# A change to a kernel

A Trainium2 kernel in raw Bass. Each change is traced through the code before it is run; then its result is given, and at the end why.

## The inputs

From the reference program:

~~~python
kernel_name = 'mk_early_fusion_d1_tok_img1024_r4_8b0485'
~~~

The reference program's inputs, by name, type and shape:

~~~text
x: float32 [4, 512, 256, 4]
txt: float32 [4, 512, 256]
L0_tok_weight: float32 [256, 4]
L0_tok_weighted_sum: float32 [256, 256]
L0_attn_Wq: float32 [256, 1024]
L0_attn_Wk: float32 [256, 1024]
L0_attn_Wv: float32 [256, 1024]
L0_attn_Wg: float32 [256, 1024]
L0_attn_bg: float32 [1024]
L0_attn_Wo: float32 [1024, 256]
L0_ffn_wqkv: float32 [2, 256, 1536]
L0_ffn_q_scale: float32 [2, 64]
L0_ffn_k_scale: float32 [2, 64]
L0_ffn_wo: float32 [2, 512, 256]
L0_ffn_ln_g: float32 [2, 256]
L0_ffn_ln_b: float32 [2, 256]
L0_ffn_w1: float32 [2, 256, 1364]
L0_ffn_b1: float32 [2, 1364]
L0_ffn_w2: float32 [2, 682, 256]
L0_ffn_b2: float32 [2, 256]
~~~

## The kernel

This version passes the check below. Parts that the changes do not touch are left out, as marked.

~~~python
import concourse.bass as bass
from concourse import mybir
from contextlib import ExitStack
F32 = mybir.dt.float32
F32R = mybir.dt.float32r
BF16 = mybir.dt.bfloat16
I32 = mybir.dt.int32
ALU = mybir.AluOpType
ACT = mybir.ActivationFunctionType
AX = mybir.AxisListType
P = 128
B, N, D = 4, 1024, 256
# ... lines 13 to 17 left out
HEADS, DH = 16, 64
INNER = HEADS * DH
PAIRS = HEADS // 2
LH = 8
LINNER = LH * DH
LPAIRS = LH // 2
# ... lines 24 to 31 left out
MASKED = -1.0e37
LOWEST = -3.0e38
RSQRT_SEED = float(0x5F3759DF)
ROPE_BASE = 10000.0
WINDOW = 128
class Memory:
# ... lines 38 to 47 left out
    def place(self, at, end, *wanted):
        out = []
        for name, shape, dt in wanted:
            size = 2 if dt == BF16 else 4
            for n in shape[1:]:
                size *= n
            out.append(self.nc.alloc_sbuf_tensor_at(name, shape, dt, offset=at))
            at += (size + 31) // 32 * 32
            assert at <= end, (name, at, end)
        return out, at
def f32(ap):
    return ap.bitcast(F32)
class Count:
    def __init__(self, sem, credit):
        self.sem, self.credit = sem, credit
    def after(self, n):
        return self.sem, self.credit + n
    def room(self, n, slots):
        return self.sem, self.credit + n + 1 - slots
class Chain:
    def __init__(self, eng, sem):
        self.eng, self.sem, self.base, self.n = eng, sem, 0, 0
# ... lines 70 to 73 left out
    def mark(self, ins):
        self.n += 1
        ins.then_inc(self.sem, 1)
    def wait(self):
        self.eng.wait_ge(self.sem, self.base + self.n)
# ... lines 79 to 84 left out
def rsqrt(nc, chain, out, tmp, val, steps=3):
    chain(nc.vector.tensor_scalar(out.bitcast(I32), val.bitcast(I32), -0.5, RSQRT_SEED, ALU.mult, ALU.add))
    for _ in range(steps):
# ... lines 88 to 92 left out
class Stats:
    def __init__(self, st, n, groups, mean, rstd, tmp, dev):
        self.st, self.n, self.groups, self.mean, self.rstd, self.tmp, self.dev = st, n, groups, mean, rstd, tmp, dev
# ... lines 96 to 98 left out
    def variance(self, nc, chain):
        n, g = self.n, self.groups
        v = self.st.rearrange("p n (g k) -> p n g k", k=3)
        mean, rstd, tmp, dev = self.mean, self.rstd, self.tmp, self.dev
# ... lines 103 to 113 left out
def tok_phase(nc, s, mem, K, A):
    ps = K.ps
    NC = DP * KC
    JT = NIMG // P
    (xin, xth, xtl), _ = mem.place(mem.x, mem.const,
                                   ("tok_x", [P, JT, D * DP], F32),
                                   ("tok_xT_hi", [P, 2, NC, P], F32R),
                                   ("tok_xT_lo", [P, 2, NC, P], F32R))
    (wh, wl, ws, wrow), _ = mem.place(mem.tail, mem.end,
                                      ("tok_w_hi", [P, NC, D], F32R), ("tok_w_lo", [P, NC, D], F32R),
                                      ("tok_ws", [P, KC, D], F32), ("tok_wrow", [P, D * DP], F32))
    (wraw, bgrest, bgpart), _ = mem.place(mem.wb, mem.wa, ("tok_w_raw", [P, NC, D], F32),
                                          ("tok_bias_rest", [3, INNER], F32), ("tok_bias_part", [3, INNER], BF16))
    assert B == 4 and JT >= KC, "one of the four weight matrices of the attention is split a batch"
    x_t = A.x.rearrange("b (j p) i d -> b j p (i d)", p=P)
    with nc.Block() as block:
        @block.sync
        def _(sp):
            sp.dma_start(K.ident[:], A.ident).then_inc(s.ident.sem, 16)
# ... lines 133 to 135 left out
            with sp.Fori(0, B) as b:
# ... lines 137 to 140 left out
                sp.dma_start(K.H[:, bass.ds(TB * b + JT, TB - JT), :], A.txt.rearrange("b (j p) c -> p (b j) c", p=P)
                             [:, bass.ds((TB - JT) * b, TB - JT), :]).then_inc(s.txt_in.sem, 16)
            sp.wait_ge(*s.txt_in.after(16 * B))
        @block.scalar
        def _(act):
# ... lines 146 to 148 left out
            for d in range(DP):
                act.wait_ge(*s.tok_wraw.after(d + 1))
                w = slice(d * KC, (d + 1) * KC)
                nc.scalar.activation(wh[:, w], wraw[:, w], ACT.Copy).then_inc(s.tok_whi.sem, 1)
            def take(b, j):
                act.wait_ge(*s.tok_mm.after(JT * b + j + 1))
                nc.scalar.activation(K.H[:, bass.ds(TB * b + j, 1), :], ps[:, 4 + j % 2:5 + j % 2, 0:D],
                                     ACT.Copy).then_inc(s.tok_h.sem, 1)
            with act.Fori(0, B) as b:
                for j in range(JT):
                    act.wait_ge(*s.tok_mm.room(JT * b + j, 2))
                    for half in range(2):
                        act.wait_ge(*s.tok_xt.after(2 * (JT * b + j) + half + 1))
                        nc.scalar.activation(xth[:, j % 2, 4 * half:4 * half + 4, :].rearrange("p c t -> p (c t)"),
                                             ps[:, 2 * (j % 2) + half, :], ACT.Copy).then_inc(s.tok_hi.sem, 1)
                    if j:
                        take(b, j - 1)
                    if j >= JT - KC:
                        c = j - (JT - KC)
                        act.wait_ge(*s.attn_w.after(16 * len(K.attn_raw)))
                        nc.scalar.activation(K.attn_wh[:, bass.ds(b, 1), c], K.attn_wraw[:, bass.ds(b, 1), c],
                                             ACT.Copy).then_inc(s.attn_whi.sem, 1)
                take(b, JT - 1)
        @block.vector
        def _(dve):
# ... lines 174 to 176 left out
            dve.wait_ge(*s.ident.after(16))
# ... lines 178 to 197 left out
            for d in range(DP):
                dve.wait_ge(*s.tok_whi.after(d + 1))
                w = slice(d * KC, (d + 1) * KC)
                nc.vector.tensor_tensor(wl[:, w], wraw[:, w], f32(wh[:, w]), ALU.subtract).then_inc(s.tok_wlo.sem, 1)
            with dve.Fori(0, B) as b:
                for j in range(JT):
                    for half in range(2):
                        dve.wait_ge(*s.tok_hi.after(2 * (JT * b + j) + half + 1))
                        nc.vector.tensor_tensor(
# ... lines 207 to 209 left out
                            ALU.subtract).then_inc(s.tok_lo.sem, 1)
# ... lines 211 to 217 left out
        def _(pe):
            pe.wait_ge(*s.ident.after(16))
# ... lines 220 to 249 left out
def attention_phase(nc, s, mem, K, A):
    ps = K.ps
    H = K.H
# ... lines 253 to 259 left out
    (xth, xtl, th, og), _ = mem.place(
        mem.x, mem.const, ("attn_xT_hi", [P, KC, N], F32R), ("attn_xT_lo", [P, KC, N], F32R),
        ("attn_tanh", [P, 2, INNER], F32), ("attn_out", [P, 2, INNER], F32))
    (ks, vs, kv, oth, otl), _ = mem.place(
        mem.wb, mem.wa, ("attn_k", [P, 2, INNER], F32), ("attn_v", [P, 2, PAIRS, VC], F32),
        ("attn_kv", [P, PAIRS, OC], F32), ("attn_oT_hi", [P, PAIRS, P], F32R),
        ("attn_oT_lo", [P, PAIRS, P], F32R))
    (qt, ex, xn, o1, ones, mean, rs, tmp, dev, st, z, zd), _ = mem.place(
        mem.tail, mem.end, ("attn_qT", [P, PAIRS, 2 * P], F32), ("attn_exp", [P, 2, 512], F32),
        ("attn_xn", [P, 2, D], F32), ("attn_o1", [P, 2, 384], F32),
        ("attn_ones", [3, P], BF16), ("attn_mean", [P, TB], F32), ("attn_rstd", [P, TB], F32),
        ("attn_tmp", [P, TB], F32), ("attn_dev", [P, TB, 2], F32), ("attn_stats", [P, TB, 6], F32),
        ("attn_z", [P, 6], F32), ("attn_den", [P, 6], F32))
# ... lines 273 to 278 left out
    with nc.Block() as block:
        @block.sync
        def _(sp):
# ... lines 282 to 287 left out
        def _(pool):
# ... lines 289 to 293 left out
            nc.gpsimd.tensor_tensor(wol[:], woraw[:], f32(woh[:]), ALU.subtract).then_inc(s.attn_wo_lo.sem, 1)
        @block.scalar
        def _(act):
            nc.scalar.activation(woh[:], woraw[:], ACT.Copy).then_inc(s.attn_wo_hi.sem, 1)
            def xt_hi(t_bank, tile, hi_n, full_n):
                act.wait_ge(*s.attn_t_full.after(full_n + 1))
                nc.scalar.activation(xth[:, :, tile * P:(tile + 1) * P],
                                     ps[:, t_bank, 0:D].rearrange("p (c t) -> p c t", c=KC),
                                     ACT.Copy).then_inc(s.attn_t_hi.sem, 1)
# ... lines 303 to 314 left out
            def ot_hi(b, u, which):
                act.wait_ge(*s.attn_t_full.after(t_fill(b, u, 2) if which else t_fill(b, u, -3)))
                for half in range(2):
                    k = 3 * which + half
                    act.wait_ge(*s.attn_t_full.after(t_fill(b, u, k) + 1))
                    nc.scalar.activation(oth[:, 4 * half:4 * half + 4, :].rearrange("p c t -> p (c t)"),
                                         ps[:, 6 + k % 2], ACT.Copy).then_inc(s.attn_t_hi.sem, 1)
            def value(b, j, half):
                act.wait_ge(*s.attn_kv_mm.room(TB * b + j, 2))
                act.wait_ge(*s.attn_b_full.after(AB * b + 2 * j + half + 1))
                nc.scalar.activation(vs[:, j % 2, 4 * half:4 * half + 4, 0:P],
                                     ps[:, 2 + half].rearrange("p (m c) -> p m c", m=4),
                                     ACT.Copy).then_inc(s.attn_b_done.sem, 1)
# ... lines 328 to 361 left out
        def _(dve):
# ... lines 363 to 366 left out
            def normalise(tile, j):
                nc.vector.tensor_scalar(xn[:, j % 2], H[:, tile, :], mean[:, j:j + 1], rs[:, j:j + 1],
                                        ALU.subtract, ALU.mult).then_inc(s.attn_xn.sem, 1)
            def xt_lo(t_bank, tile, hi_n):
                dve.wait_ge(*s.attn_t_hi.after(hi_n + 1))
                cols = slice(tile * P, (tile + 1) * P)
                nc.vector.tensor_tensor(xtl[:, :, cols], ps[:, t_bank, 0:D].rearrange("p (c t) -> p c t", c=KC),
                                        f32(xth[:, :, cols]), ALU.subtract).then_inc(s.attn_t_done.sem, 1)
# ... lines 375 to 385 left out
            def feature(n, at, dst):
# ... lines 387 to 391 left out
                nc.vector.scalar_tensor_tensor(dst, src, 0.0, e, ALU.max, ALU.add).then_inc(s.attn_feat.sem, 1)
            def ot_lo(b, u, which):
                for half in range(2):
                    dve.wait_ge(*s.attn_t_hi.after(t_hi(b, u, 2 * which + half) + 1))
                    m = slice(4 * half, 4 * half + 4)
                    nc.vector.tensor_tensor(otl[:, m, :].rearrange("p c t -> p (c t)"), ps[:, 6 + (3 * which + half) % 2],
                                            f32(oth[:, m, :].rearrange("p c t -> p (c t)")),
                                            ALU.subtract).then_inc(s.attn_t_done.sem, 1)
            def residual(b, u, which):
                dve.wait_ge(*s.attn_t_full.after(t_fill(b, u, 3 * which + 2) + 1))
                tile = H[:, bass.ds(TB * b + 2 * u - 2 + which, 1), :]
                nc.vector.tensor_tensor(tile, ps[:, 6 + which % 2:7 + which % 2, 0:D], tile,
                                        ALU.add).then_inc(s.attn_t_done.sem, 1)
            def gated(b, n, *groups):
                for g in groups:
# ... lines 407 to 418 left out
                    nc.vector.scalar_tensor_tensor(og[:, n % 2, m0 * P:m1 * P], th[:, n % 2, m0 * P:m1 * P], 1.0,
                                                   o1[:, g % 2, 0:w * P], ALU.add, ALU.mult).then_inc(s.attn_o.sem, 1)
# ... lines 421 to 482 left out
        def _(pe):
            def xt(bank, xn_n, slot, fill_n):
# ... lines 485 to 557 left out
            for j in range(TB):
                xt(6 + j % 2, j, j % 2, j)
# ... lines 560 to 564 left out
            with pe.Fori(0, B) as b:
# ... lines 566 to 574 left out
                for u in range(TB // 2 + 1):
# ... lines 576 to 606 left out
                    if u:
                        for w in range(2):
                            xt(6 + w, TB * (b + 1) + 2 * u - 2 + w, w, t_fill(b, u, 6 + w))
                    if u < TB // 2:
                        outputs(b, u, 1, 2)
def wait(eng, count, n):
    if not isinstance(n, int) or n > 0:
        eng.wait_ge(*count.after(n))
def local_phase(nc, s, mem, K, A, layer):
    ps, X, H = K.ps, K.X, K.H
    wh, wl, woh, wol = K.qkv_h, K.qkv_l, K.wo_h, K.wo_l
    LW = KC * 3 * LINNER + LPAIRS * D
# ... lines 619 to 646 stand in the diff
            rebase and rebase(None)
            step(n, n % 2, True, n >= 1, n >= 2, n >= 3)
        with eng.Fori(2, T // 2) as p:
            rebase and rebase(p - 2)
            piece and piece(p - 2)
            for r in range(2):
                step(2 * p + r, r, True, True, True, True)
# ... lines 654 to 656 left out
    with nc.Block() as block:
        @block.sync
        def _(sp):
            sp.dma_start(flags[:], A.flags).then_inc(s.const_in.sem, 16)
# ... lines 661 to 663 left out
            for dst, src in ((cos[:], A.rope_cos), (sin[:], A.rope_sin), (prev[:], A.mask_prev),
                             (mask_o[:, P:2 * P], A.mask_cur), (mask_e[:, 0:P], A.mask_cur),
                             (mask_o[:, 0:P], A.mask_prev), (negs[:], A.negs),
                             (qks[:, 0, :], A.ffn_q_scale[layer:layer + 1].to_broadcast([P, DH])),
                             (qks[:, 1, :], A.ffn_k_scale[layer:layer + 1].to_broadcast([P, DH]))):
                sp.dma_start(dst, src).then_inc(s.const_in.sem, 16)
# ... lines 670 to 672 left out
            with sp.Fori(0, T // 2) as p:
                for r in range(2):
                    sp.wait_ge(*s.y_done.after(2 * p + r + 1))
                    sp.wait_ge(*K.rows_stored[r].after(16 * (layer * T // 2 + p)))
                    sp.dma_start(A.scratch[bass.ds((2 * p + r) * P + 1, P), :].rearrange("(o p) c -> p o c", o=1),
                                 X[:, bass.ds(2 * p + r, 1), P:D]).then_inc(K.rows_stored[r].sem, 16)
            sp.wait_ge(*K.mlp_in.after(16 * len(K.mlp_loads(layer)) * (layer + 1)))
        @block.gpsimd
# ... lines 681 to 699 stand in the diff
                pool.wait_ge(*s.rnorm.after(t + 1))
# ... lines 701 to 716 stand in the diff
                tile = bass.ds(t, 1)
                if layer == 0:
                    return nc.scalar.activation(dst, H[:, tile], ACT.Identity, bias=nmr[:, tile], scale=rs[:, tile])
                return nc.scalar.activation(dst, X[:, tile], ACT.Copy)
            def x_copy(t, r):
                normalise(xc[:, r:r + 1], t).then_inc(s.x_copied.sem, 1)
            def x_hi(t, r):
                wait(act, s.x_t, t + 1)
                nc.scalar.activation(xt[:, r, 0, :].rearrange("p (c w) -> p c w", w=XW)[:, :, 0:P],
                                     ps[:, XT, 0:D].rearrange("p (c w) -> p c w", c=KC),
                                     ACT.Copy).then_inc(s.x_hi.sem, 1)
            def exps(t, pair):
                wait(act, s.masked, 4 * t + pair + 1)
                if pair == 0:
                    wait(act, s.inverted, t)
                for e in range(2):
                    h = 2 * pair + e
                    v = pm[:, pair, e * 2 * P:(e + 1) * 2 * P]
                    last = nc.scalar.activation(v, v, ACT.Exp, bias=nb[:, h:h + 1], scale=-1.0,
                                                accum_out=rsum[:, h:h + 1])
                last.then_inc(s.exped.sem, 1)
            def probs_out(t, pair):
                wait(act, s.p_t, 4 * t + pair + 1)
# ... lines 740 to 748 stand in the diff
                    nc.scalar.activation(vv[:, r], ps[:, V], ACT.Copy).then_inc(s.v_done.sem, 1)
                if a:
                    wait(act, s.qk_full, n + 1)
                    wait(act, s.sq_summed, n)
                    nc.scalar.activation(sq[:], ps[:, QK:QK + 2], ACT.Square).then_inc(s.squared.sem, 1)
                if b:
                    for k, dst in enumerate((qt[:], kt[:, 1 - r])):
                        wait(act, s.qk_t, 2 * (n - 1) + k + 1)
                        nc.scalar.activation(dst.rearrange("p m t -> p (m t)"), ps[:, TQ + k],
                                             ACT.Copy).then_inc(s.qk_done.sem, 1)
                if c:
                    for pair in range(LPAIRS):
                        probs_out(n - 2, pair)
                if a:
                    x_hi(n + 1, 1 - r)
# ... lines 764 to 773 stand in the diff
            def ffn_piece(k):
                act.wait_ge(*K.mlp_in.after(16 * len(K.mlp_loads(layer)) * (layer + 1)))
                piece = bass.ds((FW // SPLITS) * k, FW // SPLITS)
                nc.scalar.activation(K.w_h[:, piece], K.w_raw[:, piece], ACT.Copy).then_inc(s.ffn_hi.sem, 1)
            if layer == 0:
                act.wait_ge(*s.stats.after(1))
            x_copy(0, 0)
            x_copy(1, 1)
            if layer == 0:
                act.wait_ge(*K.local_in.after(16 * len(K.local_loads(layer))))
                for piece in PIECES:
                    nc.scalar.activation(K.local_h[:, piece], K.local_raw[:, piece], ACT.Copy).then_inc(s.w_hi.sem, 1)
# ... lines 786 to 788 left out
        def _(dve):
            chain = Chain(dve, s.dve.sem)
            if layer == 0:
                Stats(K.h_stats[:], T, 2, mean[:], rs[:], tmp32[:], dev[:]).finish(nc, chain)
                nc.vector.scalar_tensor_tensor(nmr[:], mean[:], -1.0, rs[:], ALU.mult,
                                               ALU.mult).then_inc(s.stats.sem, 1)
            def x_lo(t, r):
# ... lines 796 to 801 stand in the diff
            def score(t, h, mask):
                pair, e = h // 2, h % 2
                bank, at = (QK if pair < 2 else TQ) + e, pair % 2 * 2 * P
                last = nc.vector.tensor_tensor_reduce(
                    pm[:, pair, e * 2 * P:(e + 1) * 2 * P], ps[:, bank, at:at + 2 * P],
                    mask[:], -8.0, -LOWEST, ALU.add, ALU.min, nb[:, h:h + 1])
                if e:
# ... lines 809 to 837 stand in the diff
                    wait(dve, s.qk_t, 2 * n)
                    w = bass.ds(n % TB, 1)
                    q = ps[:, QK:QK + 2].rearrange("p a (h d) -> p a h d", d=DH)
                    cw = cos[:, w].rearrange("p o a d -> p a o d").to_broadcast([P, 2, LH, DH])
                    nc.vector.tensor_tensor(t1[:].rearrange("p a (h d) -> p a h d", d=DH), q, cw, ALU.mult)
                    t2v = t2[:].rearrange("p a (h d) -> p a h d", d=DH)
                    for e in range(2):
                        here, there = slice(e * HF, (e + 1) * HF), slice((1 - e) * HF, (2 - e) * HF)
                        sw = sin[:, w, :, here].rearrange("p o a d -> p a o d").to_broadcast([P, 2, LH, HF])
                        last = nc.vector.tensor_tensor(t2v[:, :, :, here], q[:, :, :, there], sw, ALU.mult)
                    last.then_inc(s.turned.sem, 1)
                if d:
                    wait(dve, s.y_full, n - 2)
                    if layer == 0:
                        wait(dve, s.x_kept, n - 2)
# ... lines 853 to 883 stand in the diff
                    nc.vector.tensor_tensor(K.local_l[:, piece], K.local_raw[:, piece], f32(K.local_h[:, piece]),
                                            ALU.subtract).then_inc(s.w_lo.sem, 1)
# ... lines 886 to 891 stand in the diff
                                               qks[:, :, (1 - e) * HF:(2 - e) * HF].unsqueeze(1)
# ... lines 893 to 899 stand in the diff
                    chain.rebase(chain.base + chain.n)
                    return
                if before is None:
                    before = chain.base + chain.n
                else:
                    assert chain.n == PER_PAIR, (chain.n, PER_PAIR)
                chain.rebase(before + PER_PAIR * p)
            schedule(dve, step, rebase)
        @block.tensor
        def _(pe):
            def x_t(t, r):
                wait(pe, s.x_copied, t + 1)
                for c in range(KC):
                    last = nc.tensor.transpose(ps[:, XT, c * P:(c + 1) * P],
                                               xc[:, r, c * P:(c + 1) * P], K.ident[:])
                last.then_inc(s.x_t.sem, 1)
            def project(r, w, bank):
                cols = slice(w * LINNER, (w + 1) * LINNER)
                for c in range(KC):
                    at = XW * c - c
                    last = matmul3(nc, ps[:, bank], xt[:, r, 0, at:at + P], xt[:, r, 1, at:at + P],
                                   wh[:, c, cols], wl[:, c, cols], c == 0, c == KC - 1)
                return last
            def score(half):
                bank = QK if half == 0 else TQ
                for pair in (2 * half, 2 * half + 1):
                    for e in range(2):
                        rows, at = slice(e * DH, (e + 1) * DH), pair % 2 * 2 * P
                        last = nc.tensor.matmul(ps[:, bank + e, at:at + 2 * P], qt[rows, pair, :],
# ... lines 929 to 935 stand in the diff
                last.then_inc(s.p_t.sem, 1)
            def values():
                for pair in range(LPAIRS):
                    for w in range(2):
                        for e in range(2):
                            h = 2 * pair + e
                            last = nc.tensor.matmul(ps[e * DH:(e + 1) * DH, OT, pair * P:(pair + 1) * P],
                                                    vv[:, w, h * DH:(h + 1) * DH],
# ... lines 944 to 955 stand in the diff
                if a:
                    wait(pe, s.turned, n)
                    wait(pe, s.masked, 4 * (n - 1) - 2)
                    project(r, 0, QK)
                    project(r, 1, QK + 1).then_inc(s.qk_full.sem, 1)
                if b:
                    wait(pe, s.rotated, n)
                    wait(pe, s.masked, 4 * (n - 1))
                    for k in range(2):
                        for m in range(LPAIRS):
# ... lines 966 to 975 stand in the diff
                        cols = slice(m * P, (m + 1) * P)
                        last = matmul3(nc, ps[:, OT, 0:D], oth[:, cols], otl[:, cols], woh[:, m, :], wol[:, m, :],
# ... lines 978 to 997 stand in the diff
                        wait(pe, s.turned, n + 1)
                    score(0)
# ... lines 1000 to 1005 stand in the diff
            if layer == 0:
                pe.wait_ge(*s.w_lo.after(len(PIECES)))
            schedule(pe, step)
def mlp_phase(nc, s, mem, K, A, layer, last_layer):
    ps, X = K.ps, K.X
    w1h, w1l, w2h, w2l = K.w1_h, K.w1_l, K.w2_h, K.w2_l
# ... lines 1012 to 1015 left out
    n = f"m{layer}_"
    (sh, hn, hf, nh, nl, gl, uf, uh, ul, xb, st, mean, rs, tmp, dev), _ = mem.place(
        K.mlp_end, mem.end, (n + "shifted", [P, 2, G, P], F32), (n + "hn", [P, G, D], F32),
# ... lines 1019 to 1021 left out
        (n + "mean", [P, G], F32), (n + "rstd", [P, G], F32), (n + "tmp", [P, G], F32), (n + "dev", [P, G, 4], F32))
# ... lines 1023 to 1029 left out
    with nc.Block() as block:
        @block.sync
        def _(sp):
# ... lines 1033 to 1036 left out
            with sp.Fori(0, NG // 2) as p:
                for r in range(2):
# ... lines 1039 to 1043 left out
                    sp.dma_start(sh[:, 1 - r], A.scratch[bass.ds((g + 1) % NG * GT, GT), :]
                                 .rearrange("(j p) c -> p j c", p=P)).then_inc(s.sh_in[1 - r].sem, 16)
            if last_layer:
                out = A.out.rearrange("b (j p) c -> p (b j) c", p=P)
                with sp.Fori(0, NG // 2) as p:
                    for r in range(2):
                        sp.wait_ge(*s.y_done.after(G * (2 * p + r) + G))
                        sp.dma_start(out[:, bass.ds(G * (2 * p + r), G), :], X[:, bass.ds(G * (2 * p + r), G), :]
# ... lines 1052 to 1059 left out
        def _(pool):
            with pool.Fori(0, NG) as g:
                if not last_layer:
                    pool.wait_ge(*s.local_hi.after(g + 1))
                    piece = bass.ds(K.local_piece * g, K.local_piece)
                    nc.gpsimd.tensor_tensor(K.local_l[:, piece], K.local_raw[:, piece], f32(K.local_h[:, piece]),
                                            ALU.subtract)
                tiles = bass.ds(G * g, G)
                pool.wait_ge(*s.y_done.room(G * g + G - 1, G))
                nc.gpsimd.tensor_tensor(xb[:], X[:, tiles], K.b2[:, layer].unsqueeze(1).to_broadcast([P, G, D]),
                                        ALU.add).then_inc(s.based.sem, 1)
                if last_layer:
                    pool.wait_ge(*s.based.after(2 * g + 1))
                    nc.gpsimd.tensor_tensor(xb[:], xb[:], K.H[:, tiles], ALU.add).then_inc(s.based.sem, 1)
        @block.scalar
        def _(act):
            def hidden_hi(c, at):
                act.wait_ge(*s.u.after(at + 1))
                act.wait_ge(*s.w2_done.room(at, 2))
                nc.scalar.activation(uh[rest(c), c % 2], uf[rest(c), c % 2], ACT.Copy).then_inc(s.u_hi.sem, 1)
            def normed_hi(r, count):
                for c in range(KC):
                    act.wait_ge(*s.hf.after(KC * count + c + 1))
                    nc.scalar.activation(nh[:, r, c], hf[:, c], ACT.Copy).then_inc(s.n_hi.sem, 1)
            def group(g, r):
                for c in range(C):
# ... lines 1086 to 1095 left out
                    if c == 2 and not last_layer:
                        act.wait_ge(*K.local_in.after(16 * len(K.local_loads(layer)) * (layer + 2)))
                        piece = bass.ds(K.local_piece * g, K.local_piece)
                        nc.scalar.activation(K.local_h[:, piece], K.local_raw[:, piece],
                                             ACT.Copy).then_inc(s.local_hi.sem, 1)
# ... lines 1101 to 1105 left out
        def _(dve):
# ... lines 1107 to 1118 left out
            def normalise(g, r):
                first = G * (g % NG)
                for j in range(G):
                    nc.vector.tensor_scalar(hn[:, j:j + 1, 0:P], X[:, bass.ds(first + j, 1), 0:P], mean[:, j:j + 1],
                                            rs[:, j:j + 1], ALU.subtract, ALU.mult)
                    last = nc.vector.tensor_scalar(hn[:, j, P:D], sh[:, r, j], mean[:, j:j + 1], rs[:, j:j + 1],
                                                   ALU.subtract, ALU.mult)
                last.then_inc(s.normed.sem, 1)
            def scaled(count):
                for c in range(KC):
                    dve.wait_ge(*s.n_t.after(KC * count + c + 1))
                    nc.vector.tensor_scalar(hf[:, c], ps[:, 6 + c], K.lg[:, layer, c:c + 1], K.lb[:, layer, c:c + 1],
                                            ALU.mult, ALU.add).then_inc(s.hf.sem, 1)
            def normed_lo(r, count):
                for c in range(KC):
                    dve.wait_ge(*s.n_hi.after(KC * count + c + 1))
                    nc.vector.tensor_tensor(nl[:, r, c], hf[:, c], f32(nh[:, r, c]), ALU.subtract).then_inc(s.n_lo.sem, 1)
            def hidden(c, at, between=None):
                bank, rows, col = 2 * (c % 2), rest(c), c if c < HC else 2 * HC
                dve.wait_ge(*s.gelu.after(at + 1))
                nc.vector.scalar_tensor_tensor(uf[rows, c % 2], ps[rows, bank], K.b1[rows, layer, col:col + 1],
                                               gl[rows, c % 2], ALU.add, ALU.mult).then_inc(s.u.sem, 1)
                between and between()
                dve.wait_ge(*s.u_hi.after(at + 1))
                nc.vector.tensor_tensor(ul[rows, c % 2], uf[rows, c % 2], f32(uh[rows, c % 2]),
                                        ALU.subtract).then_inc(s.u_lo.sem, 1)
            def residual(g):
                dve.wait_ge(*s.w2_done.after(C * (g + 1)))
                dve.wait_ge(*s.based.after((2 if last_layer else 1) * (g + 1)))
                for j in range(G):
                    nc.vector.tensor_tensor(X[:, bass.ds(G * g + j, 1)], ps[:, 4 + j // 2:5 + j // 2, j % 2 * D:(j % 2 + 1) * D],
                                            xb[:, j:j + 1], ALU.add).then_inc(s.y_done.sem, 1)
# ... lines 1151 to 1184 left out
        def _(pe):
# ... lines 1186 to 1229 left out
class TokCounts:
    def __init__(self, count):
        self.ident = count("ident")
# ... lines 1233 to 1270 left out
class LocalCounts:
    def __init__(self, count, first):
# ... lines 1273 to 1279 left out
        self.const_in = count("const_in")
# ... lines 1281 to 1283 left out
        self.rnorm = count("rnorm")
        self.rotated = count("rotated")
        self.set = count("set")
        self.ffn_hi = count("ffn_hi")
        self.x_t = count("x_t")
        self.x_hi = count("x_hi")
# ... lines 1290 to 1299 stand in the diff
        self.squared = count("squared")
        self.v_full = count("v_full")
        self.o_full = count("o_full")
        self.v_done = count("v_done")
        self.qk_done = count("qk_done")
        self.dve = count("dve")
        self.x_copied = count("x_copied")
        self.x_done = count("x_done")
        self.scored = count("scored")
# ... lines 1309 to 1315 stand in the diff
        self.y_done = count("y_done", 4)
        self.based = count("based")
        self.local_hi = count("local_hi")
        self.u = count("u", 2)
        self.w2_done = count("w2_done", 2)
        self.u_hi = count("u_hi")
# ... lines 1322 to 1333 left out
class Arrays:
    def __init__(self, aps, out, scratch):
# ... lines 1336 to 1352 left out
        self.flags = aps["flags"]
        self.ident = aps["ident"]
        self.mask_cur = aps["mask_cur"]
        self.mask_prev = aps["mask_prev"]
        self.negs = aps["negs"]
# ... lines 1358 to 1363 left out
def build(nc, names, aps, out):
    mem = Memory(nc)
    ctx = ExitStack()
    with ctx:
        credited = []
        def count(name, credit=0):
            c = Count(ctx.enter_context(nc.semaphore("s_" + name)), credit)
            if credit:
                credited.append(c)
            return c
        K = Kept()
        tok_s, attention_s = TokCounts(count), AttentionCounts(count)
        local_s = [LocalCounts(lambda name, credit=0: count(f"l{layer}_{name}", credit), layer == 0) for layer in range(2)]
        mlp_s = [MlpCounts(lambda name, credit=0: count(f"m{layer}_{name}", credit)) for layer in range(2)]
        A = Arrays(dict(zip(names, aps)), out,
                   nc.dram_tensor("shifted", [N * B + 1, P], F32, kind="Internal").ap())
        K.ps = ctx.enter_context(nc.psum_tensor("ps", [P, 8, 512], F32))
        (K.H, K.X), _ = mem.place(mem.h, mem.const, ("h", [P, T, D], F32), ("x", [P, T, D], F32))
        (K.ident, K.b1, K.b2, K.lg, K.lb, K.zrow, K.attn_bgrows, K.h_stats), _ = mem.place(
            mem.const, mem.wb, ("ident", [P, P], F32),
# ... lines 1384 to 1387 left out
        (K.attn_wh, K.attn_wl, K.attn_woh, K.attn_wol), _ = mem.place(
            mem.wa, mem.tail, ("attn_w_hi", [P, 4, KC, INNER], F32R), ("attn_w_lo", [P, 4, KC, INNER], F32R),
            ("attn_wo_hi", [P, PAIRS, D], F32R), ("attn_wo_lo", [P, PAIRS, D], F32R))
        (K.attn_wraw,), at = mem.place(mem.wa + 4 * KC * INNER * 4, mem.tail, ("attn_w_raw", [P, 4, KC, INNER], F32))
        (K.attn_woraw,), _ = mem.place(at + PAIRS * D * 4, mem.tail, ("attn_wo_raw", [P, PAIRS, D], F32))
        K.attn_raw = [(K.attn_wraw[:, n], w.rearrange("(c p) n -> p c n", p=P))
                      for n, w in enumerate((A.attn_Wq, A.attn_Wk, A.attn_Wv, A.attn_Wg))]
        K.attn_raw.append((K.attn_woraw[:], A.attn_Wo.rearrange("(m p) n -> p m n", p=P)))
        K.attn_bias = A.attn_bg.rearrange("(a n) -> a n", a=1).to_broadcast([3, INNER])
        F = HC * P
        K.ffn_consts = [(K.b2[:], A.ffn_b2.rearrange("(a l) n -> a l n", a=1).to_broadcast([P, 2, D]))]
        for layer in range(2):
# ... lines 1400 to 1408 left out
        (K.local_h, K.local_l), _ = mem.place(mem.wb, mem.wa, ("local_w_hi", [P, LW], F32R), ("local_w_lo", [P, LW], F32R))
        (K.local_raw,), _ = mem.place(mem.wb + LW * 4, mem.wa, ("local_w_raw", [P, LW], F32))
        K.qkv_h, K.qkv_l, K.qkv_raw = (w[:, 0:QW].rearrange("p (c n) -> p c n", c=KC)
                                       for w in (K.local_h, K.local_l, K.local_raw))
        K.wo_h, K.wo_l, K.wo_raw = (w[:, QW:LW].rearrange("p (m n) -> p m n", n=D)
                                    for w in (K.local_h, K.local_l, K.local_raw))
        K.local_piece = LW // (T // 4)
        (K.w_h, K.w_l), K.mlp_end = mem.place(mem.wa, mem.tail, ("ffn_w_hi", [P, FW], F32R), ("ffn_w_lo", [P, FW], F32R))
        (K.w_raw,), _ = mem.place(mem.wa + FW * 4, mem.tail, ("ffn_w_raw", [P, FW], F32))
# ... lines 1418 to 1421 left out
        K.w1_h, K.w1_l, K.w1_raw = w1_of(K.w_h), w1_of(K.w_l), w1_of(K.w_raw)
        K.w2_h, K.w2_l, K.w2_raw = w2_of(K.w_h), w2_of(K.w_l), w2_of(K.w_raw)
# ... lines 1424 to 1434 left out
        K.local_loads, K.mlp_loads = local_loads, mlp_loads
        K.local_in, K.mlp_in = count("local_in"), count("mlp_in")
        K.rows_stored = [count(f"rows_stored{r}", 16) for r in range(2)]
        with nc.Block() as block:
            @block.gpsimd
            def _(pool):
# ... lines 1441 to 1444 left out
        for layer in range(2):
            local_phase(nc, local_s[layer], mem, K, A, layer)
            mlp_phase(nc, mlp_s[layer], mem, K, A, layer, layer == 1)
def arrays(inputs):
# ... lines 1449 to 1460 left out
    cos = np.stack([both(c * scale, c * scale), both(c / scale, c / scale)], 1)
    sin = np.stack([both(-sn * scale, sn * scale), both(-sn / scale, sn / scale)], 1)
# ... lines 1463 to 1468 left out
    out["flags"] = np.tile(np.where(first, 0.0, 1.0).astype(np.float32), (P, 1))
    out["negs"] = np.tile(np.where(first, MASKED, 0.0).astype(np.float32), (P, 1))
# ... lines 1471 to 1483 left out
~~~

## The check

Each version is built for the chip and then run in the instruction-level simulator with its race detector on. The run must end, and the outputs must be finite and agree with the reference within bounds. A version can fail by a data race, a semaphore race, a deadlock, NaN or inf, wrong values, a read of memory that it has not written, or a refusal by the build. The simulator fills memory that was never written with NaN and refuses most reads of bytes that still belong to an earlier tile.

## Change 1, to the kernel above

~~~diff
--- before.py
+++ after.py
@@ -619,28 +619,28 @@
     PIECES = [slice(i, i + LW // 4) for i in range(0, LW, LW // 4)]
     XW = P + 2
     HF = DH // 2
-    (idle, one, xc, xt, sq, t1, t2, qt, kt, vv, pm, pt, on, spread, oth, otl, cos, sin, mask_e, mask_o, prev, flags, negs, qks,
-     ss, rn, tmp, nb, rsum, rinv, mean, rs, nmr, tmp32, dev), _ = mem.place(
+    (idle, xc, xt, sq, t1, t2, qt, kt, vv, pm, pt, oth, otl, cos, sin, mask_e, mask_o, prev, flags, negs, qks,
+     ss, ssc, rn, tmp, nb, rsum, rinv, mean, rs, nmr, tmp32, dev), _ = mem.place(
         K.mlp_end, mem.end,
-        (f"l{layer}_idle", [P, 1], F32), (f"l{layer}_one", [P, 1], F32), (f"l{layer}_x", [P, 2, D], F32),
+        (f"l{layer}_idle", [P, 1], F32), (f"l{layer}_x", [P, 2, D], F32),
         (f"l{layer}_xT", [P, 2, 2, 2 * XW], F32R), (f"l{layer}_sq", [P, 2, LINNER], F32),
         (f"l{layer}_t1", [P, 2, LINNER], F32), (f"l{layer}_t2", [P, 2, LINNER], F32),
         (f"l{layer}_qT", [P, LPAIRS, P], F32),
         (f"l{layer}_kT", [P, 2, LPAIRS, P], F32), (f"l{layer}_v", [P, 2, LINNER], F32),
         (f"l{layer}_probs", [P, LPAIRS, 4 * P], F32), (f"l{layer}_probsT", [P, LPAIRS, 4 * P], F32),
-        (f"l{layer}_oT", [P, LINNER], F32), (f"l{layer}_spread", [P, LINNER], F32), (f"l{layer}_oT_hi", [P, LINNER], F32R),
+        (f"l{layer}_oT_hi", [P, LINNER], F32R),
         (f"l{layer}_oT_lo", [P, LINNER], F32R), (f"l{layer}_cos", [P, TB, 2, DH], F32),
         (f"l{layer}_sin", [P, TB, 2, DH], F32), (f"l{layer}_mask_even", [P, 2 * P], F32),
         (f"l{layer}_mask_odd", [P, 2 * P], F32), (f"l{layer}_mask_prev", [P, P], F32),
         (f"l{layer}_flags", [P, T // 2], F32), (f"l{layer}_negs", [P, T // 2], F32),
-        (f"l{layer}_qkscale", [P, 2, DH], F32), (f"l{layer}_ss", [P, 2 * LH], F32),
+        (f"l{layer}_qkscale", [P, 2, DH], F32), (f"l{layer}_ss", [P, 2 * LH, 2], F32), (f"l{layer}_ss_kept", [P, 2 * LH], F32),
         (f"l{layer}_rnorm", [P, 2 * LH], F32), (f"l{layer}_tmp", [P, 2 * LH], F32),
         (f"l{layer}_negmax", [P, LH], F32), (f"l{layer}_rowsum", [P, LH], F32),
         (f"l{layer}_rowinv", [P, LH], F32), (f"l{layer}_mean", [P, T], F32),
         (f"l{layer}_rstd", [P, T], F32), (f"l{layer}_shift", [P, T], F32),
         (f"l{layer}_tmp32", [P, T], F32), (f"l{layer}_dev", [P, T, 2], F32))
     QK, V, TQ, OT = 0, 2, 3, 7
-    XT, RB = 5, 6
+    XT = 5
     PT = (5, 6, 5, 6)
     def schedule(eng, step, rebase=None, piece=None):
         for n in range(4):
@@ -681,19 +681,25 @@
         def _(pool):
             nc.gpsimd.memset(K.w1_raw[:, :, 2 * HC * P + HR:2 * HC * P + GR], 0.0)
             nc.gpsimd.memset(K.w_raw[:, KC * W1C + HC * D:FW], 0.0).then_inc(s.padded.sem, 1)
-            nc.gpsimd.memset(one[:], 1.0)
+            nc.gpsimd.memset(ss[:], 1e-24)
             nc.gpsimd.memset(kt[:, 1], 0.0)
             nc.gpsimd.memset(vv[:, 1], 0.0)
             nc.gpsimd.memset(xt[:, 1].bitcast(F32), 0.0).then_inc(s.set.sem, 1)
-            def spread_out(t):
-                wait(pool, s.r_t, t)
+            def normalise(t, r):
                 pool.wait_ge(*s.inverted.after(t + 1))
-                wide = rinv[:].unsqueeze(2).to_broadcast([P, LH, DH])
-                nc.gpsimd.tensor_tensor(spread[:].rearrange("p (h d) -> p h d", d=DH), wide,
-                                        one[:].unsqueeze(2).to_broadcast([P, LH, DH]), ALU.mult).then_inc(s.spread.sem, 1)
-            def window(t, late=True):
+                for pair in range(LPAIRS):
+                    v = pm[:, pair].rearrange("p (e k) -> p e k", e=2)
+                    nc.gpsimd.tensor_tensor(v, v, rinv[:, 2 * pair:2 * pair + 2].unsqueeze(2).to_broadcast([P, 2, 2 * P]),
+                                            ALU.mult).then_inc(s.scaled.sem, 1)
+            def even_mask(t):
+                wait(pool, s.masked, 4 * (t - 1))
+                nc.gpsimd.tensor_tensor(mask_e[:, P:2 * P], prev[:], negs[:, bass.ds(t // 2, 1)].to_broadcast([P, P]),
+                                        ALU.add).then_inc(s.mask_set.sem, 1)
+            def window(t, r, late=True):
                 if late:
-                    spread_out(t - 2)
+                    normalise(t - 2, r)
+                if r == 1:
+                    even_mask(t - 1)
                 pool.wait_ge(*s.turned.after(t + 1))
                 nc.gpsimd.tensor_tensor(t1[:], t1[:], t2[:], ALU.add).then_inc(s.summed.sem, 1)
                 pool.wait_ge(*s.summed.after(t + 1))
@@ -701,16 +707,17 @@
                 r = t1[:].rearrange("p a (h d) -> p (a h) d", d=DH)
                 nc.gpsimd.tensor_tensor(r, r, rn[:].unsqueeze(2).to_broadcast([P, 2 * LH, DH]),
                                         ALU.mult).then_inc(s.rotated.sem, 1)
+            pool.wait_ge(*s.const_in.after(160))
             for t in range(4):
-                window(t, t >= 2)
+                window(t, t % 2, t >= 2)
             with pool.Fori(2, T // 2) as p:
-                window(2 * p)
+                window(2 * p, 0)
                 pool.wait_ge(*s.ffn_hi.after(p - 1))
                 piece = bass.ds((FW // SPLITS) * (p - 2), FW // SPLITS)
                 nc.gpsimd.tensor_tensor(K.w_l[:, piece], K.w_raw[:, piece], f32(K.w_h[:, piece]), ALU.subtract)
-                window(2 * p + 1)
+                window(2 * p + 1, 1)
             for t in (T - 2, T - 1):
-                spread_out(t)
+                normalise(t, t % 2)
         @block.scalar
         def _(act):
             def normalise(dst, t):
@@ -740,9 +747,8 @@
                 nc.scalar.activation(pt[:, pair], ps[:, PT[pair]], ACT.Copy).then_inc(s.p_done.sem, 1)
             def step(n, r, a, b, c, d):
                 if d:
-                    wait(act, s.o_norm, n - 2)
-                    wait(act, s.y_full, n - 3)
-                    nc.scalar.activation(oth[:], on[:], ACT.Copy).then_inc(s.o_hi.sem, 1)
+                    wait(act, s.o_full, n - 2)
+                    nc.scalar.activation(oth[:], ps[:, OT], ACT.Copy).then_inc(s.o_hi.sem, 1)
                 if c:
                     wait(act, s.v_full, n - 1)
                     wait(act, s.o_full, n - 2)
@@ -764,10 +770,6 @@
                     x_copy((n + 2) % T, r)
                     if layer == 0:
                         normalise(X[:, bass.ds(n, 1)], n).then_inc(s.x_kept.sem, 1)
-                if c:
-                    wait(act, s.r_t, n - 1)
-                    wait(act, s.o_done, n - 2)
-                    nc.scalar.activation(on[:], ps[:, RB], ACT.Copy).then_inc(s.r_out.sem, 1)
                 if b:
                     for pair in range(LPAIRS):
                         exps(n - 1, pair)
@@ -796,6 +798,7 @@
                 wait(dve, s.x_hi, t + 1)
                 hi, lo = (xt[:, r, k, :].rearrange("p (c w) -> p c w", w=XW)[:, :, 0:P] for k in (0, 1))
                 nc.vector.tensor_tensor(lo, ps[:, XT, 0:D].rearrange("p (c w) -> p c w", c=KC), f32(hi), ALU.subtract)
+            def x_edge(t, r):
                 flag = 1.0 if r else flags[:, bass.ds(t // 2 % (T // 2), 1)]
                 nc.vector.tensor_scalar(xt[:, r, :, XW - 1:XW], f32(xt[:, 1 - r, :, 2 * XW - 3:2 * XW - 2]), flag, None,
                                         ALU.mult).then_inc(s.x_done.sem, 1)
@@ -809,29 +812,26 @@
                     last.then_inc(s.masked.sem, 1)
             def rnorm(k):
                 if k == 0:
-                    return nc.vector.tensor_scalar(ss[:], ss[:], 1e-24, None, ALU.max)
+                    return nc.vector.tensor_reduce(ssc[:], ss[:], AX.X, ALU.max)
                 if k == 1:
-                    return nc.vector.tensor_scalar(rn[:].bitcast(I32), ss[:].bitcast(I32), -0.5, RSQRT_SEED,
+                    return nc.vector.tensor_scalar(rn[:].bitcast(I32), ssc[:].bitcast(I32), -0.5, RSQRT_SEED,
                                                    ALU.mult, ALU.add)
                 if k % 3 == 2:
                     return nc.vector.tensor_tensor(tmp[:], rn[:], rn[:], ALU.mult)
                 if k % 3 == 0:
-                    return nc.vector.scalar_tensor_tensor(tmp[:], tmp[:], -0.5, ss[:], ALU.mult, ALU.mult)
+                    return nc.vector.scalar_tensor_tensor(tmp[:], tmp[:], -0.5, ssc[:], ALU.mult, ALU.mult)
                 return nc.vector.scalar_tensor_tensor(rn[:], tmp[:], 1.5, rn[:], ALU.add, ALU.mult)
             LAST = 10
             def step(n, r, a, b, c, d):
                 mask = mask_o if r == 0 else mask_e
-                if b and r == 1:
-                    chain(nc.vector.tensor_scalar(mask_e[:, P:2 * P], prev[:], negs[:, bass.ds((n - 1) // 2, 1)], None,
-                                                  ALU.add))
                 if c:
                     wait(dve, s.exped, 4 * (n - 1))
-                    wait(dve, s.spread, n - 2)
+                    wait(dve, s.scaled, 4 * (n - 2))
                     nc.vector.reciprocal(rinv[:], rsum[:]).then_inc(s.inverted.sem, 1)
                 if d:
                     wait(dve, s.o_hi, n - 2)
                     wait(dve, s.y_full, n - 3)
-                    nc.vector.tensor_tensor(otl[:], on[:], f32(oth[:]), ALU.subtract).then_inc(s.o_done.sem, 1)
+                    nc.vector.tensor_tensor(otl[:], ps[:, OT], f32(oth[:]), ALU.subtract).then_inc(s.o_done.sem, 1)
                 if a:
                     wait(dve, s.squared, n + 1)
                     wait(dve, s.summed, n)
@@ -853,31 +853,35 @@
                     tile = X[:, bass.ds(n - 3, 1), :]
                     nc.vector.tensor_tensor(tile, ps[:, OT:OT + 1, 0:D], tile, ALU.add).then_inc(s.y_done.sem, 1)
                 if a:
-                    nc.vector.tensor_reduce(ss[:], sq[:].rearrange("p a (h d) -> p (a h) d", d=DH), AX.X,
+                    nc.vector.tensor_reduce(ss[:, :, 0], sq[:].rearrange("p a (h d) -> p (a h) d", d=DH), AX.X,
                                             ALU.add).then_inc(s.sq_summed.sem, 1)
-                    wait(dve, s.sq_summed, n + 1)
-                    chain(rnorm(0))
-                    wait(dve, s.rotated, n)
-                    chain(rnorm(1))
-                    chain.mark(rnorm(2))
                     x_lo(n + 1, 1 - r)
+                k = 0
                 for h in range(LH):
                     if b:
+                        if h == 0 and r == 1:
+                            wait(dve, s.mask_set, (n + 1) // 2)
                         if h % 4 == 0:
                             wait(dve, s.masked, 4 * (n - 1) + h // 2)
                             wait(dve, s.scored, 2 * (n - 1) + h // 4 + 1)
                             nc.vector.memset(idle[:], 0.0)
                         score(n - 1, h, mask)
-                    if a:
-                        chain.wait()
-                        if 3 + h < LAST:
-                            chain.mark(rnorm(3 + h))
-                        else:
-                            rnorm(LAST).then_inc(s.rnorm.sem, 1)
-                if c:
-                    wait(dve, s.o_full, n - 1)
-                    wait(dve, s.r_out, n - 1)
-                    nc.vector.tensor_tensor(on[:], ps[:, OT], on[:], ALU.mult).then_inc(s.o_norm.sem, 1)
+                    if a and h == 1:
+                        x_edge(n + 1, 1 - r)
+                    if a and h >= 2:
+                        for _ in range(2):
+                            if k == 0:
+                                wait(dve, s.sq_summed, n + 1)
+                            if k == 1:
+                                wait(dve, s.rotated, n)
+                            if k:
+                                chain.wait()
+                            if k < LAST:
+                                chain.mark(rnorm(k))
+                            elif k == LAST:
+                                rnorm(LAST).then_inc(s.rnorm.sem, 1)
+                                break
+                            k += 1
             if layer == 0:
                 for k, piece in enumerate(PIECES):
                     dve.wait_ge(*s.w_hi.after(k + 1))
@@ -886,6 +890,7 @@
             dve.wait_ge(*s.set.after(1))
             dve.wait_ge(*s.const_in.after(160))
             x_lo(0, 0)
+            x_edge(0, 0)
             nc.vector.tensor_tensor(cos[:], cos[:], qks[:].unsqueeze(1).to_broadcast([P, TB, 2, DH]), ALU.mult)
             for e in range(2):
                 last = nc.vector.tensor_tensor(sin[:, :, :, e * HF:(e + 1) * HF], sin[:, :, :, e * HF:(e + 1) * HF],
@@ -893,7 +898,7 @@
                                                .to_broadcast([P, TB, 2, HF]), ALU.mult)
             chain(last)
             before = None
-            PER_PAIR = 1 + 2 * LAST
+            PER_PAIR = 2 * LAST
             def rebase(p):
                 nonlocal before
                 if p is None:
@@ -929,7 +934,7 @@
                                                 kt[rows, :, pair, :], start=True, stop=True)
                 last.then_inc(s.scored.sem, 1)
             def probs_t(t, pair):
-                wait(pe, s.exped, 4 * t + pair + 1)
+                wait(pe, s.scaled, 4 * t + pair + 1)
                 for k in range(4):
                     last = nc.tensor.transpose(ps[:, PT[pair], k * P:(k + 1) * P],
                                                pm[:, pair, k * P:(k + 1) * P], K.ident[:])
@@ -944,12 +949,6 @@
                                                     pt[:, pair, (2 * e + w) * P:(2 * e + w + 1) * P],
                                                     start=(w == 0), stop=(w == 1))
                 last.then_inc(s.o_full.sem, 1)
-            def inverses():
-                for pair in range(LPAIRS):
-                    last = nc.tensor.transpose(ps[:, RB, pair * P:(pair + 1) * P],
-                                               spread[:, pair * P:(pair + 1) * P],
-                                               K.ident[:])
-                last.then_inc(s.r_t.sem, 1)
             def step(n, r, a, b, c, d):
                 if a or b:
                     wait(pe, s.x_done, n + 1)
@@ -966,10 +965,6 @@
                             last = nc.tensor.transpose(ps[:, TQ + k, m * P:(m + 1) * P], t1[:, k, m * P:(m + 1) * P],
                                                        K.ident[:])
                         last.then_inc(s.qk_t.sem, 1)
-                if c:
-                    probs_t(n - 2, 0)
-                    wait(pe, s.r_out, n - 2)
-                    probs_t(n - 2, 1)
                 if d:
                     wait(pe, s.o_done, n - 2)
                     for m in range(LPAIRS):
@@ -978,20 +973,20 @@
                                        m == 0, m == LPAIRS - 1)
                     last.then_inc(s.y_full.sem, 1)
                 if c:
+                    probs_t(n - 2, 0)
+                    wait(pe, s.p_done, 4 * (n - 2))
+                    probs_t(n - 2, 1)
+                if b:
+                    wait(pe, s.v_done, n - 1)
+                    project(1 - r, 2, V).then_inc(s.v_full.sem, 1)
+                if c:
                     for pair in (2, 3):
                         wait(pe, s.p_done, 4 * (n - 2) + pair - 1)
                         probs_t(n - 2, pair)
-                if b:
-                    wait(pe, s.v_done, n - 1)
-                    project(1 - r, 2, V).then_inc(s.v_full.sem, 1)
                 if a:
                     if c:
                         wait(pe, s.p_done, 4 * (n - 2) + 3)
                     x_t(n + 1, 1 - r)
-                if c:
-                    wait(pe, s.spread, n - 1)
-                    wait(pe, s.p_done, 4 * (n - 1))
-                    inverses()
                 if b:
                     wait(pe, s.qk_done, 2 * n)
                     if a:
@@ -1000,6 +995,7 @@
                     score(1)
                 if c:
                     wait(pe, s.v_done, n - 1)
+                    wait(pe, s.p_done, 4 * (n - 1))
                     wait(pe, s.y_done, n - 2)
                     values()
             x_t(0, 0)
@@ -1290,10 +1286,9 @@
         self.exped = count("exped")
         self.p_t = count("p_t")
         self.p_done = count("p_done")
-        self.r_t = count("r_t")
-        self.r_out = count("r_out")
-        self.spread = count("spread")
         self.inverted = count("inverted")
+        self.scaled = count("scaled")
+        self.mask_set = count("mask_set")
         self.sq_summed = count("sq_summed")
         self.o_hi = count("o_hi")
         self.qk_full = count("qk_full")
@@ -1309,7 +1304,6 @@
         self.masked = count("masked")
         self.o_done = count("o_done")
         self.y_full = count("y_full")
-        self.o_norm = count("o_norm")
 class MlpCounts:
     def __init__(self, count):
         self.normed = count("normed", 1)
~~~

### Trace

1. The hunks, in order.
 - Placement: `one`, `on` and `spread` go; `ss` becomes [P, 16, 2] and `ssc` [P, 16] is new. Bank name `RB` (6) goes.
 - Pool: memset of `ss`; `normalise` scales `pm` in place by `rinv` (`scaled`); `even_mask` writes `mask_e[:, P:2P]` (`mask_set`); a wait on `const_in` 160.
 - Scalar: `oth` comes straight from `ps[:, OT]`; the `on` copy and the `y_full` wait go.
 - Vector: `x_edge` is split from `x_lo`; `rnorm(0)` is a max reduce into `ssc`; the mask write goes; `otl` reads OT; the rnorm links move to h ≥ 2; `PER_PAIR` is 20.
 - Tensor: `probs_t` waits on `scaled`; `inverses` goes; y, transposes and V projection are reordered.
 - Counters: `r_t`, `r_out`, `spread`, `o_norm` out; `scaled`, `mask_set` in.

2. Space and operands. Two 2048-byte buffers and a small one leave, about 128 bytes arrive, so the region shrinks. The operands of the new Pool instructions (`pm`, `rinv`, `prev`, `negs`, `mask_e`, `ss`) are in SBUF, which fits the Trainium skill's PSUM page, where GpSimd cannot touch PSUM. `otl` has one PSUM input. `v` is [P, 2, 256] and `rinv[:, 2*pair:2*pair+2]` broadcasts to the same shape; e selects h = 2·pair + e, as in `exps`.

3. Is `ss[:, :, 1]` written before the reduce? Pool memsets all of `ss`, and the later `xt` memset raises `set`. Vector runs `dve.wait_ge(*s.set.after(1))` before the schedule, so the memset also precedes the write of `ss[:, :, 0]`. Max of sum and 1e-24 equals the old clamp. `kt` and `vv` rest on the same increment.

4. The rnorm chain. With a true: h=2 gives k=0,1; h=3 gives 2,3; h=4 gives 4,5; h=5 gives 6,7; h=6 gives 8,9; h=7 gives k=10, raises `rnorm`, breaks. Marks per step are k=0..9, ten, so two steps give 20 = `2 * LAST`; the mask's former extra mark is gone, which accounts for the dropped 1. k=0 waits `sq_summed` n+1. k=1 waits `rotated` n before rewriting `rn`, and Pool raised that after its last read of `rn` and after `rnorm` n. `ssc` is last read at k=9, waited for at k=10. The counts agree.

5. The even mask. In window(1), `even_mask(0)` waits 4·(−1), skipped. In window(3), `even_mask(2)` waits `masked` 4, all four pairs of tile 0, its last reader. In window(2p+1) it reads column p of `negs` and writes `mask_e` after `masked` 4(2p−1), which covers tile 2p−2. Vector at n=1 waits `mask_set` 1, at n=3 waits 2, at n=2p+1 waits p+1. `negs` and `prev` are among ten DMAs: flags plus nine in the loop, 160. At step n=3 Pool needs `inverted` 2, which Vector raised at the head of step 3, before its `mask_set` wait. No cycle there.

6. The life of `pm`. Vector scores tile n−1, Scalar exponentiates, Pool scales, the tensor engine transposes. Pool waits `inverted` t+1, raised only after `exped` 4(n−1) with n = t+2, so all exponentials are in. `probs_t` waits `scaled` 4t+pair+1. Could Vector overwrite `pm` with tile n−1 too early? It waits `scored` 2(n−1)+1, raised by `score(0)` after all four `probs_t(n-2, ...)` in the same step; the Trainium skill's TensorE page states that matmuls complete in program order. `rinv` is rewritten after `scaled` 4(n−2), all pairs through tile n−3. At n=2 that wait is skipped and nothing has read it. The tail calls `normalise(T-2)` and `normalise(T-1)`, met by `inverted` T−1 and T at steps T and T+1.

7. Does losing `wait(act, s.y_full, n - 3)` expose `oth`? Scalar now waits `o_full` n−2, raised by `values()` at the end of tensor step n−1. The y matmul of tile n−4 stands earlier in that same step, so in-order completion covers its read of `oth`. At n=4, `o_full` 2 comes from step 3, after that step's y for tile 0. `otl` retains its own `y_full` wait.

8. Bank 7. `values()` fills it; Scalar reads after `o_full`, Vector after `o_hi`, and the y product waits `o_done` n−2, so both reads are over. Vector adds y after `y_full`; the next `values()` waits `y_done` n−2. At n=3 these are `o_full` 1, `o_hi` 1, `o_done` 1, `y_full` 1, `y_done` 1. Every handover carries a semaphore, which meets the skill's bank-by-bank guard.

9. Banks 5 and 6. Pair 0 writes bank 5 in step n after `x_t(n)` was put there in step n−1. The step begins with `x_done` n+1, raised by `x_edge(n)`, behind `x_lo(n)` on Vector and thus behind `x_hi(n)`. Step T still has b true and waits; step T+1 follows no new `x_t`. Pair 2 waits `p_done` 4(n−2)+1, pair 3 waits +2, `x_t(n+1)` waits +3. Pair 1 in bank 6 waits `p_done` 4(n−2), the last copy of the previous tile. `pt` is complete for `values()` through `p_done` 4(n−1).

10. Splitting `x_edge`. It writes column 129, outside `x_lo`'s columns 0..127 and 130..257. It reads column 257 of the other slot, whose low part came from the previous step's `x_lo`; that step's later chain marks were waited for. May Scalar overwrite that slot's high part first? `x_hi(n+2)` needs `x_t(n+2)` in tensor step n+1, which starts after `x_done` n+2. The V projection reading the slot being edged stands before `x_t(n+1)` and so before `x_hi` and `x_lo`.

11. A cycle across engines at step n? Vector heads with `exped` of Scalar step n−1, then `o_hi`, which needs tensor step n−1. Tensor step n: QK projection, q/k transposes (Pool window n−1), y (`o_done`), pair 0 (`scaled`, Pool after `inverted` n−1), V projection (`v_done` n−1, raised by Scalar after `v_full` n−1 of the prior step), pairs 2 and 3 (`p_done` from Scalar after `qk_done`), `x_t`, scores. Vector's `x_lo` wait comes after `inverted`, `o_done` and `turned`, so it holds nothing needed by `x_t`. At n=2, d is false and the o waits vanish. The order is acyclic.

12. Weighing. Lines left out, such as the schedule tail, are not guessed at. The riskiest new access is `oth` rewritten without `y_full`; `wait(act, s.o_full, n - 2)` closes it through tensor program order. The in-place scaling of `pm` is closed by `scaled` and `scored`. No fault remains in the printed lines, so the forecast is a pass.

Verdict before the run: it passes the check (chance of passing: 87 in 100).

### Result

The version passed the check. It also gave the right result on a Trainium2 chip.

## Why change 1 passed

A near version deadlocked:

~~~text
DeadlockException: Deadlock detected!
simulate(): machine quiescent with 10 timeline(s) still parked — deadlock:
  The program has branches, so an instruction said to be still to come may never run.
  Core 0: PE is stuck at I-5310 (EventSemaphore, just before kernel.py:939): s_l0_x_done (Sem172) is 33 and must be >= 34. Everything found on this core that adds to it has run; DVE I-4604 (TensorScalarPtr, kernel.py:803) is the last in program order.
[cut]
~~~

From that version to this one:

~~~diff
--- before.py
+++ after.py
@@ -974,5 +974,4 @@
                     last.then_inc(s.y_full.sem, 1)
                 if c:
-                    wait(pe, s.x_done, n + 1)
                     probs_t(n - 2, 0)
                     wait(pe, s.p_done, 4 * (n - 2))
~~~

The change moves `probs_t(n - 2, 0)` behind the y product; it still writes bank 5, which `x_t(n)` filled in step n−1. It must follow the reads of that bank. `x_lo` on Vector comes after `x_hi`, and `x_edge` then raises `s.x_done`. The line that orders this is already at the head of the tensor step: `if a or b:` with `wait(pe, s.x_done, n + 1)`.

The near version repeated that wait under `if c:`. There it also runs in step T + 1, where c is true but a and b are false. `x_edge(0, 0)` and one `x_edge(n + 1, 1 - r)` for each step with a true give T + 1 increments. The scratch array of N·B + 1 rows puts T at 32, so the total is 33. Step T = 32 asks for 33 and is served; step 33 asks for 34.

The message says this: `s_l0_x_done` is 33, must be >= 34, and everything that adds to it has run. The parked PE wait is the added line; I-4604 is the last increment, a tensor-scalar as in `x_edge`.

Step 33 needs no such wait. No `x_t` follows `x_t(T)`, whose readers step 32 awaited, and pair 2 of step 32 is copied out before `wait(pe, s.p_done, 4 * (n - 1))` lets `values()` go. The deciding rule, that a wait may not exceed the increments issued, comes from the code and the message.

The trace in hindsight. The forecast was right. Step 9 decided it: "Step T still has b true and waits; step T+1 follows no new `x_t`", which is the very difference from the near version. Recounted: ten marks a step and 20 a pair, ten DMAs giving 160, and at n=3 five counters at 1. The tail claims in steps 6 and 9 lean on the left-out end of `schedule`; the near message confirms a tensor step asking for 34. Step 11 checks the cycle for a general step and n=2, without a count for the last steps. The pass settles its doubt about deadlock, and step 12's about `oth` without `y_full`, for the runs made.

To carry over. When a reorder in a pipelined schedule moves a bank's reuse or its wait, count the semaphore's total increments against the value asked in the drain steps, where the producing stage is off, and check that the bank's last readers were already awaited there.
